# A change to a kernel

A Trainium2 kernel in raw Bass. Each change is traced through the code before it is run; then its result is given, and at the end why.

## The inputs

From the reference program:

~~~python
kernel_name = 'mk_perceiver_d2_seqx_r4_4dc64f'
~~~

The reference program's inputs, by name, type and shape:

~~~text
x: float32 [16, 64, 256]
ctx_1024: float32 [16, 1601, 256]
L0_xattn_Wq: float32 [256, 256]
L0_xattn_bq: float32 [256]
L0_xattn_Wk: float32 [256, 256]
L0_xattn_bk: float32 [256]
L0_xattn_Wv: float32 [256, 256]
L0_xattn_bv: float32 [256]
L0_attn_in_proj_w: float32 [1024, 256]
L0_attn_in_proj_b: float32 [1024]
L0_attn_conv_w: float32 [512, 1, 4]
L0_attn_conv_b: float32 [512]
L0_attn_x_proj_w: float32 [48, 512]
L0_attn_dt_proj_w: float32 [512, 16]
L0_attn_dt_proj_b: float32 [512]
L0_attn_A_log: float32 [512, 16]
L0_attn_D_param: float32 [512]
L0_attn_out_proj_w: float32 [256, 512]
L0_attn_out_proj_b: float32 [256]
L0_ffn_W_fc: float32 [1024, 256]
L0_ffn_W_proj: float32 [256, 1024]
L1_xattn_Wq: float32 [256, 256]
L1_xattn_bq: float32 [256]
L1_xattn_Wk: float32 [256, 256]
L1_xattn_bk: float32 [256]
L1_xattn_Wv: float32 [256, 256]
L1_xattn_bv: float32 [256]
L1_xattn_Wo: float32 [256, 256]
L1_xattn_bo: float32 [256]
L1_attn_Wq: float32 [256, 256]
L1_attn_bq: float32 [256]
L1_attn_Wk: float32 [256, 256]
L1_attn_bk: float32 [256]
L1_attn_Wv: float32 [256, 256]
L1_attn_bv: float32 [256]
L1_attn_Wo: float32 [256, 256]
L1_attn_bo: float32 [256]
L1_attn_Wtq: float32 [2, 256]
L1_attn_btq: float32 [2]
L1_attn_Wfq: float32 [256, 2]
L1_attn_bfq: float32 [256]
L1_ffn_gate_w: float32 [256, 8]
L1_ffn_gate_b: float32 [8]
L1_ffn_w1: float32 [8, 256, 256]
L1_ffn_b1: float32 [8, 256]
L1_ffn_w2: float32 [8, 256, 256]
L1_ffn_b2: float32 [8, 256]
~~~

## The kernel

This version passes the check below. Parts that the changes do not touch are left out, as marked.

~~~python
from contextlib import ExitStack
import numpy as np
import concourse.bass as bass
from concourse import mybir
F32 = mybir.dt.float32
F32R = mybir.dt.float32r
BF16 = mybir.dt.bfloat16
U32 = mybir.dt.uint32
ALU = mybir.AluOpType
ACT = mybir.ActivationFunctionType
AX = mybir.AxisListType
P = 128
# ... lines 13 to 15 left out
TILES = TOK // P
# ... lines 17 to 28 left out
H, DH = 16, 16
HG = P // DH
DV = DH + 1
# ... lines 32 to 54 left out
def rowvec(k, name):
    return k.rows[:, ROWV[name], :]
def layer_norm(nc, k, tag, loads=None):
    with ExitStack() as ctx:
# ... lines 59 to 94 left out
        def _(e):
            e.wait_ge(s_dve, 3 if tag == "ln0" else 2)
            e.activation(sd[:, :], veps[:, :], ACT.Sqrt).then_inc(s_sd, 1)
            for t in range(TILES):
                e.wait_ge(s_tp, t + 1)
                e.activation(k.xT[:, :, t * P:(t + 1) * P],
                             tp[t % 4][:, 0:D].rearrange("p (c n) -> p c n", c=KD), ACT.Copy
# ... lines 102 to 129 left out
    at = (n // (2 * CH) * CH + c) * P
# ... lines 131 to 138 left out
def cross_attention(nc, k, loads):
    scale = 1.0 / float(D) ** 0.5
    with ExitStack() as ctx:
# ... lines 142 to 153 left out
        on = sb("on", [P, D])
        onT = sb("onT", [P, KD, P])
        S = ps("S", [P, 4 * HALF])
# ... lines 157 to 169 left out
        s_pv = sem("a_pv")
# ... lines 171 to 192 left out
        def keys(c):
            return slice(c, c + (P - 1) * ROWS + 1, ROWS) if c < ROWS else slice(MAIN, LK)
# ... lines 195 to 197 left out
        def _(e):
# ... lines 199 to 201 left out
            for i in range(2, TILES + 1):
# ... lines 203 to 205 left out
                if i >= 3:
                    e.wait_ge(s_pv, i - 2)
# ... lines 208 to 210 left out
        def _(e):
            e.wait_ge(k.s_w0, k.n_w0)
            def project(half):
                for n in range(4 * half, 4 * half + 4):
# ... lines 215 to 217 left out
                    w, src = ((k.wq0, k.xT), (k.wk0T, qT))[part]
                    for c in range(KD):
                        i = e.matmul(tps[n % 2][:, :], w[:, c, m * P:(m + 1) * P],
                                     src[:, c, h * HALF:(h + 1) * HALF], start=c == 0, stop=c == 1)
# ... lines 222 to 292 left out
            for i in range(1, TILES + 2):
# ... lines 294 to 306 left out
                if i <= TILES:
# ... lines 308 to 314 left out
                    values(i - 1, 3).then_inc(s_pv, 1)
# ... lines 316 to 319 left out
        def _(e):
            def move(half):
                for n in range(4 * half, 4 * half + 4):
# ... lines 323 to 327 left out
                    else:
                        e.activation(qkT[:, m, h * HALF:(h + 1) * HALF], tps[n % 2][:, :], ACT.Copy
# ... lines 330 to 336 left out
            def root(g):
                ts = slice(NORMED[g][0], NORMED[g][-1] + 1)
                e.wait_ge(s_ln, 3 * g + 2)
                e.activation(sd[:, ts], veps[:, ts], ACT.Sqrt).then_inc(s_sd, 1)
            def move_normed(n):
                e.wait_ge(s_tn, n + 1)
                src = (bank[0], bank[1], tps[0][:, :], tps[1][:, :])[n]
                e.activation(k.xT[:, :, 2 * n * P:(2 * n + 2) * P].rearrange("p c (u n) -> p c u n", u=2),
                             src.rearrange("p (u c n) -> p c u n", u=2, c=KD), ACT.Copy).then_inc(s_xT, 1)
# ... lines 346 to 348 left out
            for i in range(1, TILES + 2):
                if i >= 2:
# ... lines 351 to 353 left out
                    e.activation(onT[:, :, :], X[:, 0:D].rearrange("p (c n) -> p c n", c=KD), ACT.Copy
# ... lines 355 to 370 left out
        def _(e):
# ... lines 372 to 374 left out
            def scale_qbk(half):
                at = slice(4 * half, 4 * half + 4)
                e.wait_ge(s_qb, half + 1)
                e.tensor_scalar(qbk[:, at], X[:, at], scale, None, ALU.mult).then_inc(s_q0, 1)
            def evacuate(i, g):
                e.wait_ge(s_tp, 4 * i + g + 1)
                if g == 0:
                    e.wait_ge(s_pv, i)
                n, c0 = len(groups[g]), groups[g][0]
                rows = n_keys(c0)
                e.tensor_copy(pT[0:rows, c0:c0 + n, :],
                              tps[g % 2][0:rows, 0:n * P].rearrange("p (c n) -> p c n", n=P)).then_inc(s_te, 1)
# ... lines 387 to 397 left out
            def deviations(g):
                ts = slice(NORMED[g][0], NORMED[g][-1] + 1)
# ... lines 400 to 405 left out
            def normalise(g):
                ts = slice(NORMED[g][0], NORMED[g][-1] + 1)
# ... lines 408 to 416 left out
            for i in range(1, TILES + 2):
# ... lines 418 to 435 left out
                if i <= TILES:
                    e.reciprocal(rinv[:, :], total[(i - 1) % 2][:, :]).then_inc(s_ri, 1)
                    e.wait_ge(s_ri, i)
                    e.wait_ge(s_pv, i)
# ... lines 440 to 451 left out
def load_states(e, m, g):
    h = UNITS[2 * g // DS][0]
    n = 2 * g % DS
    rows = m.b_dram[h, n:n + 2, :].rearrange("n t -> (n t)")
    e.dma_start(m.bs[g % SLOTS][:, :, :].rearrange("p n t -> p (n t)"),
                rows.unsqueeze(0).to_broadcast([P, 2 * HALF])).then_inc(m.s_bs[g % SLOTS], 16)
def mamba(nc, k, m, loads):
    with ExitStack() as ctx:
        sb, ps, sem = tools(nc, ctx)
        NB = 3
        Q = 2 * P
# ... lines 463 to 467 left out
        S = [k.xn[:, 4:8, :].rearrange("p t d -> p (t d)")] + [k.w_in[:, i, :] for i in range(2)]
# ... lines 469 to 471 left out
        T = ps("T", [P, 2 * HALF])
# ... lines 473 to 543 left out
        def _(e):
            def add_parts(c):
                e.wait_ge(s_fa, ac_at["ln", 2])
                hs = slice(HALF, 2 * HALF)
                e.tensor_tensor(m.delta[:, c, hs], m.delta[:, c, hs], m.du[:, c, hs], ALU.add).then_inc(s_dup, 1)
            def steps_by_input(h, c):
# ... lines 550 to 553 left out
                hs = slice(h * HALF, (h + 1) * HALF)
# ... lines 555 to 575 left out
        def _(e):
# ... lines 577 to 651 left out
            def weigh(s, b):
# ... lines 653 to 655 left out
                for q in (2 * b, 2 * b + 1):
                    if q < 3 or not on_dve(s):
                        i = e.activation(weighed[s % 2][:, q * Q:(q + 1) * Q], T[:, q * Q:(q + 1) * Q], ACT.Copy,
                                         scale=c_of(s, q))
                i.then_inc((s_e0, s_e1)[b], 1)
            def keep_sum(u, b):
# ... lines 662 to 666 left out
                w = slice(0, 2 * Q) if b == 0 else slice(2 * Q, 3 * Q)
                e.activation(ysb[:, w], Y[:, w], ACT.Copy).then_inc(s_yc, 1)
# ... lines 669 to 672 left out
            e.activation(CT[:, :, :], T[:, 0:TILES * 2 * DS].rearrange("p (t n) -> p t n", n=2 * DS), ACT.Copy
# ... lines 674 to 691 left out
        def _(e):
# ... lines 693 to 707 left out
            def keep_rows(h):
                hs = slice(h * HALF, (h + 1) * HALF)
# ... lines 710 to 717 left out
            def add_parts(c):
                e.wait_ge(s_fa, ac_at["ln", c // 2])
                hs = slice(0, HALF)
# ... lines 721 to 759 left out
            def weigh(s):
# ... lines 761 to 764 left out
                src = T[:, 3 * Q:4 * Q]
                if n == 0:
                    i = e.tensor_scalar(acc[u % 2][:, :], src, c_of(s, 3), None, ALU.mult)
                else:
                    e.wait_ge(s_q, dve_before(s))
                    i = e.scalar_tensor_tensor(acc[u % 2][:, :], src, c_of(s, 3), acc[u % 2][:, :], ALU.mult, ALU.add)
# ... lines 771 to 815 left out
        def _(e):
# ... lines 817 to 842 left out
            def add(s, b):
# ... lines 844 to 847 left out
                w = slice(2 * b * Q, (3 if b and on_dve(s) else 2 * b + 2) * Q)
# ... lines 849 to 934 left out
SPAN = 32
HC = H * SPAN // P
LEAD = 3
def ffn_and_heads(nc, k):
    beta, thr, spikes = 0.9, 1.0, 5
    scale = float(DH) ** -0.5
    with ExitStack() as ctx:
# ... lines 942 to 969 left out
        v2 = [spent[:, i * nv:(i + 1) * nv].rearrange("p (h b u d) -> p h b u d", b=2, u=2, d=DV) for i in range(2)]
        ri = sb("hri", [P, H])
        on = sb("hon", [P, D])
# ... lines 973 to 977 left out
        S = [ps(f"hS{i}", [P, 2 * HALF]) for i in range(2)]
        T = [ps(f"hT{i}") for i in range(2)]
# ... lines 980 to 985 left out
        s_sn = sem("h_sn")
# ... lines 987 to 997 left out
        s_v2 = sem("h_v2")
        s_pv = sem("h_pv")
# ... lines 1000 to 1036 left out
        def _(e):
            for p in range(QUARTERS):
                e.wait_ge(s_fa, ac_at["v", p])
                if p >= 2:
                    e.wait_ge(k.s_vs[p % 2], 32)
                for b in range(2):
                    e.dma_start(k.vs[64 * b:64 * b + 64, 2 * p:2 * p + 2, :, :],
                                k.vx[64 * (1 - b):64 * (1 - b) + 64, 2 * p:2 * p + 2, :, :]).then_inc(k.s_vs[p % 2], 16)
        @block.tensor
        def _(e):
# ... lines 1047 to 1077 left out
            def first_layer(q):
                tok = slice(q * QT, (q + 1) * QT)
# ... lines 1080 to 1120 left out
            def project(t):
# ... lines 1122 to 1126 left out
                if t >= LEAD + 3:
                    e.wait_ge(s_xa, t - LEAD - 2)
# ... lines 1129 to 1147 left out
            def scores(t, part):
# ... lines 1149 to 1156 left out
                for c in range(HC):
                    for j in (part, part + 2):
                        rows, h = slice(j * SPAN, j * SPAN + DH), j * HC + c
                        for b in range(2):
                            i = e.matmul(S[t % 2][64 * b:64 * b + 64, h * L:(h + 1) * L], qT[t % 4][rows, c, 64 * b:64 * b + 64],
                                         kT[t % 4][rows, c, 64 * b:64 * b + 64], start=part == 0 and c == 0, stop=False,
# ... lines 1163 to 1182 left out
            def weigh(t):
                e.wait_ge(s_v2, t + 1)
# ... lines 1185 to 1188 left out
                for g in range(2):
                    e.wait_ge(s_te, 2 * t + g + 1)
                    for h in range(4 * g, 4 * g + 4):
                        for b in range(2):
                            j = e.matmul(O[64 * b:64 * b + 64, 2 * h * DV:2 * (h + 1) * DV], pT[:, h, 64 * b:64 * b + 64],
                                         v2[t % 2][:, h, b, :, :].rearrange("p u d -> p (u d)"), start=True, stop=True)
                j.then_inc(s_pv, 1)
# ... lines 1196 to 1205 left out
            def project_out(t):
                e.wait_ge(s_oe, t + 1)
                e.wait_ge(s_b, min(t + LEAD + 3, TILES))
# ... lines 1209 to 1224 left out
            def step(i):
# ... lines 1226 to 1229 left out
                if tile(i + LEAD):
                    project(i + LEAD)
# ... lines 1232 to 1246 left out
                    turn_normed(i - 6)
            out_proj(2)
            turn_normed2(0)
            turn_normed2(1)
            first_layer(0)
            turn_normed2(2)
            out_proj(3)
            turn_value_bias()
            second_layer(0)
            keys_and_values(0)
            project_value_bias()
            first_layer(1)
            turn_normed2(3)
            second_layer(1)
            first_layer(2)
            turn_normed3(0)
            project(0)
            second_layer(2)
            project(1)
            first_layer(3)
            turn_rotated(0, 0)
            turn_normed3(1)
            turn_rotated(0, 1)
            project(2)
            second_layer(3)
            turn_rotated(1, 0)
            scores(0, 0)
            turn_rotated(1, 1)
            keys_and_values(1)
            turn_normed3(2)
            step(0)
            keys_and_values(2)
            keys_and_values(3)
            step(1)
            step(2)
            turn_normed3(3)
            for i in range(3, TILES + 2):
                step(i)
            turn_normed(2)
            turn_normed(3)
        @block.scalar
        def _(e):
            done = lambda ins, *name: mark(ins, ac_at, "ac", s_fa, *name)
            pe = lambda *name: e.wait_ge(s_fp, pe_at[name])
            ve = lambda *name: e.wait_ge(s_fv, ve_at[name])
            def root2(q):
                ts = slice(2 * q, 2 * q + 2)
                ve("ep2", q)
                done(e.activation(sd2[:, ts], veps2[:, ts], ACT.Sqrt), "r2", q)
            def move_turned2(q):
                pe("t2", q)
                done(e.activation(k.xT[:, :, 2 * q * P:(2 * q + 2) * P].rearrange("p c (u n) -> p c u n", u=2),
                                  normed[q][:, :].rearrange("p (u c n) -> p c u n", u=2, c=KD), ACT.Copy), "x2", q)
            def squares(q):
                for n in range(FM // 2):
                    p = q * (FM // 2) + n
                    pe("fc", p)
                    if p >= 2:
                        e.wait_ge(s_fa, ac_at["sq", p - 2])
                    done(e.activation(r_sb[p % 2][:, :, :], fp[p % 2].rearrange("p (u n) -> p u n", u=2), ACT.Relu), "re", p)
                    if q >= 2:
                        pe("pr", q - 2)
                    e.wait_ge(s_fa, ac_at["re", p])
                    done(e.activation(hT[q % 2][:, 2 * n:2 * n + 2, :], r_sb[p % 2][:, :, :], ACT.Square), "sq", p)
            def move_y(q):
                pe("pr", q)
                if q >= 2:
                    e.wait_ge(s_d, OPS * (q - 1))
                done(e.activation(y[q % 2][:, :], yp[q % 2], ACT.Copy), "y", q)
            def move_values(p):
                if p == 0:
                    e.wait_ge(s_z, 5)
                pe("vp", p)
                done(e.activation(k.vx[:, 2 * p:2 * p + 2, :, 0:DH], T[0][:, :].rearrange("p (u h d) -> p u h d", u=2, d=DH),
                                  ACT.Copy), "v", p)
            def root3(q):
                ts = slice(2 * q, 2 * q + 2)
                ve("ep3", q)
                done(e.activation(sd3[:, ts], veps3[:, ts], ACT.Sqrt), "r3", q)
            def move_normed3(q):
# ... lines 1327 to 1342 stand in the diff
                e.wait_ge(s_tp, 2 * t + g + 1)
                e.activation(pT[:, 4 * g:4 * g + 4, :], T[0][:, :].rearrange("p (u n) -> p u n", n=P), ACT.Copy
                             ).then_inc(s_te, 1)
            def move_out(t):
                e.wait_ge(s_ot, t + 1)
                if t:
                    e.wait_ge(s_wo, t)
                e.activation(onT[:, :, :], T[1][:, 0:D].rearrange("p (c n) -> p c n", c=KD), ACT.Copy).then_inc(s_oe, 1)
            def move_rotated(t, part):
                e.wait_ge(s_tq, 2 * t + part + 1)
                if t >= 4:
                    e.wait_ge(s_sc, t - 3)
                dst = (qT, kT)[part][t % 4]
                e.activation(dst[:, :, :], T[1][:, :].rearrange("p (c n) -> p c n", n=P), ACT.Copy
                             ).then_inc((s_qe, s_ke)[part], 1)
            def exponentials(t):
                e.wait_ge(s_sm, t + 1)
                e.activation(sm[t % 2][:, :, :], sm[t % 2][:, :, :], ACT.Exp, scale=scale).then_inc(s_ex, 1)
            def root(h):
                hs = slice(HT * h, HT * (h + 1))
                e.wait_ge(s_ln, 3 * h + 2)
                e.activation(sd[:, hs], veps[:, hs], ACT.Sqrt).then_inc(s_sd, 1)
            def move_normed(n):
                e.wait_ge(s_tx, n + 1)
                e.activation(k.xT[:, :, 2 * n * P:(2 * n + 2) * P].rearrange("p c (u n) -> p c u n", u=2),
                             T[1][:, :].rearrange("p (u c n) -> p c u n", u=2, c=KD), ACT.Copy).then_inc(s_xe, 1)
            def step(i):
                if tile(i - 1):
                    move_turned(i - 1, 0)
                if tile(i - 2):
                    move_out(i - 2)
                if tile(i - 1):
# ... lines 1375 to 1385 stand in the diff
                    move_normed(i - 6)
            root2(1)
            move_turned2(0)
            move_turned2(1)
            root2(2)
            squares(0)
            move_turned2(2)
            pe("cb", 0)
            done(e.activation(bvT[:, :, :], X[:, 0:D].rearrange("p (c n) -> p c n", c=KD), ACT.Copy), "cv", 0)
            root2(3)
            move_y(0)
            move_values(0)
            squares(1)
            move_turned2(3)
            root3(0)
            move_y(1)
            squares(2)
            move_normed3(0)
            root3(1)
            move_y(2)
            squares(3)
            move_rotated(0, 0)
            move_normed3(1)
            move_rotated(0, 1)
            root3(2)
            move_y(3)
            move_rotated(1, 0)
            move_rotated(1, 1)
            move_values(1)
            move_normed3(2)
            step(0)
            move_values(2)
            move_values(3)
            step(1)
            root3(3)
            step(2)
            move_normed3(3)
            for i in range(3, TILES + 2):
                step(i)
            root(1)
            move_normed(2)
            move_normed(3)
        @block.gpsimd
        def _(e):
            e.memset(k.vx[:, :, :, DH:DV], 1.0).then_inc(s_z, 1)
            for r in range(2):
                e.memset(rot[r][:, :, DH:SPAN], 0.0).then_inc(s_z, 1)
            e.wait_ge(s_fp, pe_at["out", 3])
            for r in range(2):
                e.memset(v2[r][:, :, :, :, :], 0.0).then_inc(s_z, 1)
            hd = DH // 2
            sn = [k.trig[:, 1, i * hd:(i + 1) * hd].unsqueeze(1).to_broadcast([P, 2 * H, hd]) for i in range(2)]
            e.wait_ge(k.s_w4, k.n_w4)
# ... lines 1439 to 1450 stand in the diff
            cs = k.trig[:, 0, :].unsqueeze(1).to_broadcast([P, 2 * H, DH])
            e.wait_ge(k.s_w4, k.n_w4)
            pe = lambda *name: e.wait_ge(s_fp, pe_at[name])
            ac = lambda *name: e.wait_ge(s_fa, ac_at[name])
            own = lambda *name: e.wait_ge(s_fv, ve_at[name])
            def done(ins, *name):
                mark(ins, ve_at, "ve", s_fv, *name)
            def residual2(g):
                pe("out", g)
                x = k.x[:, 2 * g:2 * g + 2, :].rearrange("p t d -> p (t d)")
                done(e.tensor_tensor(x, x, normed[g][:, :], ALU.add), "rs", g)
                own("rs", g)
                for t in (2 * g, 2 * g + 1):
                    j = tile_stats(e, k, t)
                done(j, "st2", g)
            def deviations2(q):
                ts = slice(2 * q, 2 * q + 2)
                if q >= 2:
                    own("st2", q)
                for t in (2 * q, 2 * q + 1):
                    j = e.bn_aggr(mv2[:, t, :], k.stats[:, t, :])
                done(j, "ag2", q)
                own("ag2", q)
                done(e.tensor_scalar(veps2[:, ts], mv2[:, ts, 1], EPS, None, ALU.add), "ep2", q)
            def normalise2(q):
                ts = slice(2 * q, 2 * q + 2)
                if q:
                    ac("r2", q)
                done(e.reciprocal(rstd2[:, ts], sd2[:, ts]), "rc2", q)
                own("rc2", q)
                for t in (2 * q, 2 * q + 1):
                    j = e.tensor_scalar(k.xn[:, t, :], k.x[:, t, :], mv2[:, t, 0:1], rstd2[:, t:t + 1],
                                        ALU.subtract, ALU.mult)
                done(j, "xn2", q)
            def spike(q, part):
                n = OPS * q + (6 if part else 0)
                def then(ins, back=0):
                    nonlocal n
                    n += 1
                    ins.then_inc(s_d, 1)
                    e.wait_ge(s_d, n - back)
                yq = y[q % 2][:, :]
                x = k.x[:, 2 * q:2 * q + 2, :].rearrange("p t d -> p (t d)")
                if part == 0:
                    ac("y", q)
                for s in ((1, 2), (3, 4))[part]:
                    cur = yq if s == 1 else mem[(s - 1) % 2][:, :]
                    then(e.scalar_tensor_tensor(drive, cur, beta, yq, ALU.mult, ALU.add), 1)
                    if s == 1:
                        then(e.tensor_scalar(cnt, cur, thr, None, ALU.is_gt), 1)
                    else:
                        then(e.scalar_tensor_tensor(cnt, cur, thr, cnt, ALU.is_gt, ALU.add), 1)
                    then(e.scalar_tensor_tensor(mem[s % 2][:, :], cur, thr, drive, ALU.is_gt, ALU.subtract,
                                                reverse1=True))
                if part:
                    cur = mem[(spikes - 1) % 2][:, :]
                    then(e.scalar_tensor_tensor(cnt, cur, thr, cnt, ALU.is_gt, ALU.add))
                    then(e.scalar_tensor_tensor(x, cnt, 1.0 / spikes, x, ALU.mult, ALU.add))
                    for t in (2 * q, 2 * q + 1):
                        j = tile_stats(e, k, t)
                    done(j, "st3", q)
            def deviations3(q):
                ts = slice(2 * q, 2 * q + 2)
                own("st3", q)
                for t in (2 * q, 2 * q + 1):
                    j = e.bn_aggr(mv3[:, t, :], k.stats[:, t, :])
                done(j, "ag3", q)
                own("ag3", q)
                done(e.tensor_scalar(veps3[:, ts], mv3[:, ts, 1], EPS, None, ALU.add), "ep3", q)
            def normalise3(q):
                ts = slice(2 * q, 2 * q + 2)
                ac("r3", q)
                done(e.reciprocal(rstd3[:, ts], sd3[:, ts]), "rc3", q)
                own("rc3", q)
                for t in (2 * q, 2 * q + 1):
                    j = e.tensor_scalar(k.xn[:, t, :], k.x[:, t, :], mv3[:, t, 0:1], rstd3[:, t:t + 1],
                                        ALU.subtract, ALU.mult)
                done(j, "xn3", q)
                own("xn3", q)
                done(e.tensor_tensor(k.x[:, ts, :], k.x[:, ts, :], cvec[:, :].unsqueeze(1).to_broadcast([P, 2, D]), ALU.add),
# ... lines 1531 to 1546 left out
            def rotate(t):
                e.wait_ge(s_cs, t + 1)
                e.wait_ge(s_sn, t + 1)
# ... lines 1550 to 1567 left out
            def divide(t):
                e.wait_ge(s_pv, t + 1)
# ... lines 1570 to 1583 left out
            def normalise(h):
                hs = slice(HT * h, HT * (h + 1))
# ... lines 1586 to 1597 left out
            def step(i):
# ... lines 1599 to 1602 left out
                if tile(i + LEAD):
                    queries(i + LEAD)
                    cosines(i + LEAD)
# ... lines 1606 to 1659 left out
def phase_and_experts(nc, k, out):
    scale = 1.0 / float(D) ** 0.5
    n_pairs = float(L * L)
    with ExitStack() as ctx:
# ... lines 1664 to 1675 left out
        dist = k.rows[:, 4:6, :].rearrange("p r d -> p (r d)").rearrange("p (t n) -> p t n", n=L)
# ... lines 1677 to 1688 left out
        reT = k.rows[0:2, 0:4, :].rearrange("p r d -> p (r d)")
# ... lines 1690 to 1702 left out
        BK = [ps(f"BK{i}") for i in range(8)]
# ... lines 1704 to 1768 left out
        def _(e):
# ... lines 1770 to 1808 left out
            for t in range(TILES):
                for c in range(KD):
                    for b in range(2):
                        q = slice(t * P + 64 * b, t * P + 64 * b + 64)
# ... lines 1813 to 1910 left out
            def output(n):
# ... lines 1912 to 1916 left out
                for g in range(2):
                    e.wait_ge(s_a, o - 2 + g + 1)
                    for u in range(2):
                        tok = slice((2 * g + u) * P, (2 * g + u + 1) * P)
# ... lines 1921 to 1953 left out
        def _(e):
# ... lines 1955 to 1957 left out
            def large(j):
                e.wait_ge(k.s_w[j % SLOTS_W], 16 * (j // SLOTS_W + 1))
                e.activation(k.w_hi[j // 2][:, j % 2, :, :], k.raw[j % SLOTS_W][:, :, :], ACT.Copy).then_inc(s_hi, 1)
# ... lines 1961 to 1965 left out
            for t in range(TILES):
                pe(("v", t))
                done(e.activation(v[:, t, :], BK[t % 4][:, 0:D + 2], ACT.Copy), ("v", t))
# ... lines 1969 to 1981 left out
            for g in range(2):
                i = e.activation(reT[:, g * HALF:(g + 1) * HALF], BK[g][0:2, :], ACT.Copy)
# ... lines 1984 to 1987 left out
            for h in range(2):
                ve(("sub", h))
                for b in range(2):
                    rows = slice(64 * b, 64 * b + 64)
                    ts = slice(HT * h, HT * (h + 1))
                    done(e.activation(pb[rows, ts, 64 * b:64 * b + 64], sm[rows, ts, :], ACT.Exp, scale=scale),
                         (("exp0", "exp")[b], h))
            def move_context(g):
                pe(("cT", g))
                src = BK[6 + g % 2][:, :].rearrange("p (u c n) -> p c u n", u=2, c=KD)
                dst = cnT[:, :, 2 * g * P:(2 * g + 2) * P].rearrange("p c (u n) -> p c u n", u=2)
                done(e.activation(dst, src, ACT.Copy), ("cT", g))
            def move_normed(h):
                for u, t in enumerate(tiles_of(h)):
                    e.wait_ge(s_tp, t + 1)
                    src = BK[6 + u % 2][:, 0:D].rearrange("p (c n) -> p c n", c=KD)
                    e.activation(k.x_hi[:, :, t * P:(t + 1) * P], src, ACT.Copy)
                    e.activation(k.xT[:, :, t * P:(t + 1) * P], src, ACT.Copy).then_inc(s_xh, 1)
# ... lines 2006 to 2019 left out
            def shares_across(h):
                e.wait_ge(s_cp, h + 1)
                e.activation(combT[:, h * HALF:(h + 1) * HALF], BK[4 + h][0:E, :], ACT.Copy).then_inc(s_ct, 1)
            move_context(0)
            pe(("pT", 1))
            done(e.activation(pT[:, HT:TILES, :], BK[5][:, :].rearrange("p (t n) -> p t n", n=P), ACT.Copy), ("pT", 1))
# ... lines 2026 to 2053 left out
        def _(e):
# ... lines 2055 to 2119 left out
            for h in range(2):
                ts = slice(HT * h, HT * (h + 1))
                done(e.tensor_tensor(sm[:, ts, :], sm[:, ts, :], mx[:, ts].unsqueeze(2).to_broadcast([P, HT, L]),
                                     ALU.subtract), ("sub", h))
            def denominators(h):
                ac(("exp", h))
                ts = slice(HT * h, HT * (h + 1))
                for b in range(2):
                    rows = slice(64 * b, 64 * b + 64)
                    i = e.reduce_sum(tot[rows, ts], pb[rows, ts, 64 * b:64 * b + 64], AX.X)
# ... lines 2130 to 2146 left out
            def normalise(h):
                hs = slice(HT * h, HT * (h + 1))
# ... lines 2149 to 2160 left out
            def rest_of_normed(h):
                for t in tiles_of(h):
                    tok = slice(t * P, (t + 1) * P)
# ... lines 2164 to 2166 left out
            def choose(h):
                hs = slice(HT * h, HT * (h + 1))
# ... lines 2169 to 2246 left out
def perceiver(nc, t, out):
    with ExitStack() as ctx:
# ... lines 2249 to 2256 left out
        k.rows = sb("rows", [P, NROWS, D])
        k.b_dram = nc.dram_tensor("b_rows", (2, DS, HALF), F32, kind="Internal").ap()
# ... lines 2259 to 2300 left out
        def load_vectors(e, a, b, s):
            e.dma_start(k.rows[:, a:b, :].rearrange("p r d -> p (r d)"),
                        t["rows"][a:b].rearrange("r d -> (r d)").unsqueeze(0).to_broadcast([P, (b - a) * D])
# ... lines 2304 to 2401 left out
        with ExitStack() as wctx:
            sb, _, _ = tools(nc, wctx)
            k.qkb = sb("qkb", [P, TILES, 2 * H, DH])
            k.vx = sb("vx", [P, TILES, H, DV])
            k.vs = sb("vs", [P, TILES, H, DV])
            k.s_vs = [sem(f"s_vs{p}") for p in range(2)]
# ... lines 2408 to 2425 left out
def layout(inputs):
    a = {n: np.asarray(v) for n, v in inputs.items()}
    T = np.transpose
# ... lines 2429 to 2436 left out
    rows = [a[n] for n in ("L0_xattn_bv", "L0_attn_out_proj_b", "L1_xattn_bq", "L1_xattn_bk", "L1_xattn_bv",
                           "L1_xattn_bo", "L1_attn_bv", "L1_attn_bo", "L1_attn_bfq")]
    return {
        "x": a["x"], "ctx": a["ctx_1024"], "ctxT": T(a["ctx_1024"], (0, 2, 1)),
        "cols": np.concatenate(cols, axis=1), "rows": np.stack(rows),
# ... lines 2442 to 2464 left out
~~~

## The check

Each version is built for the chip and then run in the instruction-level simulator with its race detector on. The run must end, and the outputs must be finite and agree with the reference within bounds. A version can fail by a data race, a semaphore race, a deadlock, NaN or inf, wrong values, a read of memory that it has not written, or a refusal by the build. The simulator fills memory that was never written with NaN and refuses most reads of bytes that still belong to an earlier tile. The race detector takes semaphore waits and drains, with what follows from them, as order. Queue order serves between TensorE's matmuls and transposes, except in the row-tile case below; on another engine it does not order a compute instruction's write after an earlier compute instruction's read, whatever the distance. It also counts as data races, when nothing orders them, two engines on one PSUM bank and 32-partition quadrant, reads included; two matmuls from different row tiles of one tiling mode into one bank and quadrant; and two Pool instructions in which different Q7 cores both read or both write the same 16 partitions, the cores being counted from each operand's start partition. A wait on an engine's compute instruction covers its earlier compute instructions. Most reads of SBUF or PSUM bytes last written under another tensor's name are refused, padding included.

## Change 1, to the kernel above

~~~diff
--- before.py
+++ after.py
@@ -1327,16 +1327,6 @@
                 pe("t3", q)
                 done(e.activation(k.xT[:, :, 2 * q * P:(2 * q + 2) * P].rearrange("p c (u n) -> p c u n", u=2),
                                   T[0][:, :].rearrange("p (u c n) -> p c u n", u=2, c=KD), ACT.Copy), "x3", q)
-            def spread_values(t):
-                e.wait_ge(k.s_vs[t // 2 % 2], 32 * (t // 4 + 1))
-                if t >= 2:
-                    e.wait_ge(s_pv, t - 1)
-                for u in range(2):
-                    rows = slice(64 * u, 64 * u + 64)
-                    for b in range(2):
-                        src = (k.vx if b == u else k.vs)[rows, t, :, :].rearrange("p (h w) d -> p h w d", w=2)
-                        j = e.activation(v2[t % 2][rows, :, b, u, :], src[:, :, u, :], ACT.Copy)
-                j.then_inc(s_v2, 1)
             def move_turned(t, g):
                 if g == 0 and t:
                     e.wait_ge(s_pv, t)
@@ -1375,11 +1365,10 @@
                     move_turned(i - 1, 1)
                 if tile(i + 2):
                     move_rotated(i + 2, 0)
-                    move_rotated(i + 2, 1)
-                if tile(i):
-                    spread_values(i)
                 if tile(i):
                     exponentials(i)
+                if tile(i + 2):
+                    move_rotated(i + 2, 1)
                 if i == 5:
                     root(0)
                 if i in (6, 7):
@@ -1439,12 +1428,29 @@
             def sines(t):
                 e.wait_ge(s_b, t + 1)
                 e.wait_ge(s_fv, ve_at["k", t // 2])
+                if t >= LEAD:
+                    e.wait_ge(s_v2, t - LEAD + 1)
                 if t >= 2:
                     e.wait_ge(s_rt, t - 1)
                 e.tensor_tensor(t2[t % 2][:, :, 0:hd], k.qkb[:, t, :, hd:DH], sn[0], ALU.mult)
                 e.tensor_tensor(t2[t % 2][:, :, hd:DH], k.qkb[:, t, :, 0:hd], sn[1], ALU.mult).then_inc(s_sn, 1)
+            def spread_values(t):
+                e.wait_ge(s_sn, min(t + LEAD, TILES))
+                e.wait_ge(k.s_vs[t // 2 % 2], 32 * (t // 4 + 1))
+                if t >= 2:
+                    e.wait_ge(s_pv, t - 1)
+                for u in range(2):
+                    rows = slice(64 * u, 64 * u + 64)
+                    for b in range(2):
+                        src = (k.vx if b == u else k.vs)[rows, t, :, :].rearrange("p (h w) d -> p h w d", w=2)
+                        j = e.tensor_copy(v2[t % 2][rows, :, b, u, :], src[:, :, u, :])
+                j.then_inc(s_v2, 1)
+            for t in range(LEAD):
+                sines(t)
             for t in range(TILES):
-                sines(t)
+                spread_values(t)
+                if tile(t + LEAD):
+                    sines(t + LEAD)
         @block.vector
         def _(e):
             bias = rowvec(k, "bq4").rearrange("p (h d) -> p h d", d=DH)
~~~

### Trace

1. Hunks in order.
   - Scalar: `spread_values` is removed (reads `k.vx`/`k.vs`, writes `v2`; waits `k.s_vs`, `s_pv`; increments `s_v2`).
   - Scalar `step`: the spread call goes, and `move_rotated(i + 2, 1)` moves behind `exponentials(i)` (bank `T[1]`, `s_ke`, `s_ex`).
   - Pool: `sines` gains a wait on `s_v2`. `spread_values` arrives with `e.tensor_copy` and a wait on `s_sn`. The loop becomes three sines, then spread/sines alternating.

2. Operand legality. `v2[t % 2][rows, :, b, u, :]` and `src[:, :, u, :]` are both 64 partitions, then 8 by DV = 17. Both lie in SBUF, since Pool already memsets `v2` and `k.vx`, and `k.vs` is allocated with `sb`. The Trainium skill's GPSIMD page forbids PSUM and lists `tensor_copy`, so the operands' memory space is legal. The dtype of `v2` is on a line left out.

3. Do different Q7 cores meet on one group of partitions? Cores count from the start partition. A copy at rows 64 to 127 uses cores 0 to 3 there, whereas memsets and sines starting at 0 use cores 4 to 7. Queue order is no help: the GPSIMD page says consecutive Pool instructions are not a barrier between cores.
   - `spread_values(0)` waits `s_sn >= min(3, 8) = 3`. That is the last of sines 0 to 2, and it covers the earlier memsets.
   - `sines(3)` waits `s_v2 >= 1`, which spread 0's last copy raises, covering its other three.
   - Middle: spread 3 waits `s_sn >= 6`; sines 6 waits `s_v2 >= 4`.
   - End: sines 7 waits 5, spread 5 waits 8, and spreads 6 and 7 follow only spreads.

   Inside a spread, `u=0` and `u=1` touch disjoint halves, always in the same core arrangement. Each alternation is therefore ordered both ways.

4. Who wrote the source bytes? The value columns come from ACT in `move_values`. The vs DMA waits `ac_at["v", p]` before it starts, so `k.s_vs >= 32` implies that `vx` pair is written too. Spreads 0 and 1 wait `s_vs[0] >= 32`; 2 and 3 wait `s_vs[1] >= 32`; 4 and 5 wait `s_vs[0] >= 64`; 6 and 7 wait `s_vs[1] >= 64`. Two DMAs of 16 per pair give exactly 32, and the later pair's DMAs start only after 32. The ones column comes from Pool's first memset; `move_values(0)` waits `s_z >= 5` (1 + 2 + 2), so the chain covers it even across cores.

5. Can `v2` be overwritten early? For t = 2, `s_pv >= 1` means `weigh(0)` has read slot 0; for t = 7, `s_pv >= 6` means `weigh(5)` is done. The zero padding of slots 0 and 1 is ordered by step 3. `weigh(t)` still waits `s_v2 >= t + 1`, and one increment per tile remains.

6. Does spread/sines close a cycle?
   - `weigh(0)` needs spread 0, which needs sines 2: `s_b >= 3`, `s_rt >= 1` and `ve_at["k", 1]`. On PE, `project(2)` and `keys_and_values(1)` precede `step(0)`, whereas `move_turned(0, 0)` puts weighing 0 in step 1.
   - Spread 2 needs sines 5 ahead of it? No: `min(2 + 3, 8) = 5` counts sines 0 to 4. Sines 4 needs `queries(4)`, from step 1, and `keys_and_values(2)`, issued before step 1; `weigh(2)` belongs to step 3.
   - Generally spread t needs sines t+2, whose projection is in step t-1, ahead of weighing t.
   - In reverse, sines t+3 needs spread t, hence `weigh(t - 2)`, of step t-1. `move_rotated(i + 2, ...)` in step i needs sines i+2, hence `weigh(i - 3)`, of step i-2.
   - Spread 4 needs `move_values(2)`, issued on ACT right after step 0.

   Every dependency points backwards. The exact DVE position of `rotate` is left out.

7. Could the moved `move_rotated(i + 2, 1)` block? `exponentials(i)` waits `s_sm >= i + 1`, which needs scores of tile i. Those use rotated tile i, moved at step i-2. A cycle would require PE to wait `s_ke` of i+2 before scores i; the prelude's order, `scores(0, 0)` between the two turns of tile 1, points the other way. PE's step body is left out.

8. Did the removed ACT waits guard anything else? `move_turned` keeps `s_pv`, `move_out` keeps `s_wo`, and `move_rotated` keeps `s_sc`. `exponentials` rewrites `sm` in place after DVE's `s_sm`, so it did not rely on spread's `s_pv`.

9. The riskiest access is the rows-64 Pool copy beside full-height sines, closed by `e.wait_ge(s_sn, min(t + LEAD, TILES))` and the paired `s_v2` wait. The unseen step orders leave a small deadlock risk. The forecast is a pass.

Verdict before the run: it passes the check (chance of passing: 83 in 100).

### Result

The version passed the check. It also gave the right result on a Trainium2 chip.

## Why change 1 passed

A near version failed with a data race:

~~~text
RaceCondition: Serialization hazard (Pool instruction with Q7 core 4 reading SBUF partitions 64-79 then Pool instruction with Q7 core 0 reading SBUF partitions 64-79): the earlier instruction is Pool instruction #114 and engine Pool is only synchronized with Pool instructions through #112 when the current instruction issues; two Q7 cores both reading, or both writing, the same 16 SBUF partitions at the same time can corrupt data and hang the Pool engine (seen on trn2 hardware). Make the Pool engine wait for the earlier instruction's completion before it issues the current one.
Earlier instruction:
[cut]
~~~

From that version to this one:

~~~diff
--- before.py
+++ after.py
@@ -1429,4 +1429,6 @@
                 e.wait_ge(s_b, t + 1)
                 e.wait_ge(s_fv, ve_at["k", t // 2])
+                if t >= LEAD:
+                    e.wait_ge(s_v2, t - LEAD + 1)
                 if t >= 2:
                     e.wait_ge(s_rt, t - 1)
@@ -1434,4 +1436,5 @@
                 e.tensor_tensor(t2[t % 2][:, :, hd:DH], k.qkb[:, t, :, 0:hd], sn[1], ALU.mult).then_inc(s_sn, 1)
             def spread_values(t):
+                e.wait_ge(s_sn, min(t + LEAD, TILES))
                 e.wait_ge(k.s_vs[t // 2 % 2], 32 * (t // 4 + 1))
                 if t >= 2:
~~~

The easiest place to break is the Pool queue itself. `sines` reads from partition 0, so cores 4 to 7 serve partitions 64 to 127. The `u = 1` copies of `spread_values` start at partition 64, so cores 0 to 3 serve the same partitions. Queue order does not separate them: the GPSIMD page of the Trainium skill says consecutive Pool instructions are not a barrier between cores, and the check counts two cores reading, or both writing, the same 16 partitions as a race.

`e.wait_ge(s_sn, min(t + LEAD, TILES))` holds each spread until the issued sines have completed: 3 for tile 0, 8 for tile 5. `e.wait_ge(s_v2, t - LEAD + 1)` does the reverse: sines 3 waits for 1, sines 7 for 5.

The near version lacked both lines. Its message reports core 4 and then core 0 reading partitions 64-79, with Pool synchronized only through #112 while #114 is the earlier instruction. Likely #114 is a `sines` multiply and the current one a `u = 1` copy, which is what the `s_sn` wait orders. The reverse order, guarded by `s_v2`, is not shown by that message (not run alone).

The trace in hindsight. The forecast was right. Step 3 decided it: it found the different core arrangements and matched both waits to them. Recounted: `s_z` reaches 1 + 2 + 2 = 5, spread 7 waits `s_pv >= 6`, sines 6 waits `s_v2 >= 4`, spread 4 waits `s_vs[0] >= 64`. Steps 6 and 7 rested partly on left-out lines, the step bodies of PE and DVE; the simulator run and the chip run end the deadlock doubt for this version. Step 2 left the dtype of `v2` open; the build accepted the copies.

To carry over. When partition-sliced work moves onto Pool beside full-height Pool instructions, count the Q7 cores from each operand's start partition and look for a completion wait in both directions of the alternation.
